# Decoder layer with self-attention, cross-attention and a top-two mixture of experts

A Trainium2 kernel in raw Bass, and a series of changes to it. Each change is traced through the code, then its result is given.

The kernel runs 3 layers of 16 steps, two sequences per step, as 48 items whose pieces are sorted by time into `ORDER`; each engine works through its own kinds in that order. PE does projections, scores, value products, transposes and experts into PSUM, ACT and DVE split FP32 values into high and low parts and evacuate PSUM, and Pool adds the output bias to the residual in `X` and computes the remainders of the query and key splits. SP loads inputs and weights and stacks the bf16 query and key parts into `QS` and `KS`, where two extra rows carry the negative row maximum into the scores. The activations stay in `X`, and splits, stacks, values, probabilities and four work banks are rotated. Counting semaphores order every producer and consumer across engines, and also the dependent steps within DVE.

## The inputs

The reference program's inputs, by name, type and shape:

~~~text
x: float32 [32, 128, 256]
ctx_1024: float32 [32, 128, 256]
mask_1x1xSxS2_ik0: int32 [1, 1, 128, 128]
L0_attn_W_qkv: float32 [256, 768]
L0_attn_b_qkv: float32 [768]
L0_attn_W_proj: float32 [256, 256]
L0_attn_b_proj: float32 [256]
L0_xattn_wq: float32 [256, 256]
L0_xattn_bq: float32 [256]
L0_xattn_wk: float32 [256, 256]
L0_xattn_bk: float32 [256]
L0_xattn_wv: float32 [256, 256]
L0_xattn_bv: float32 [256]
L0_xattn_wo: float32 [256, 256]
L0_xattn_bo: float32 [256]
L0_ffn_W_qkv: float32 [256, 768]
L0_ffn_b_qkv: float32 [768]
L0_ffn_W_gate: float32 [256, 8]
L0_ffn_b_gate: float32 [8]
L0_ffn_W_experts: float32 [8, 256, 256]
L0_ffn_b_experts: float32 [8, 256]
~~~

## The kernel

This version passes the check below. Parts that the changes do not touch are left out, as marked.

~~~python
from contextlib import ExitStack
import concourse.bass as bass
from concourse import mybir
from concourse.alu_op_type import AluOpType as ALU
ACT = mybir.ActivationFunctionType
F32 = mybir.dt.float32
F32R = mybir.dt.float32r
BF16 = mybir.dt.bfloat16
U32 = mybir.dt.uint32
AX = mybir.AxisListType
P = 128
D = 256
H = 16
DH = D // H
E = 8
B = 32
PB = 2
TOK = PB * P
NSTEP = B // PB
NL = 3
NITEM = NL * NSTEP
C = D // P
HC = H // C
QUAD = 32
SCALE = DH ** -0.5
EPS = 1e-5
MASKED = -(2.0 ** 100)
PAIRS = H // 2
VG = D + E
PARTS = 3
Q_PART = [0, 1, 0, 1, 2, 0]
K_PART = [0, 0, 1, 1, 0, 2]
ROWS = DH * len(Q_PART)
COPIES = [3, 2, 1]
MAX_PARTS = 2
RB_V = [0, 2 * D, 4 * D]
RB_O = [D, 3 * D]
RB_COLS = 4 * D + VG
PERIOD = [16.0, 17.0, 23.0]
def spaced(first, gap, count=PAIRS):
    return [first + gap * j for j in range(count)]
def plan(gap, s1, s2, proj, v, tail):
    return {
        "q": [proj], "qe": [proj + 1.5], "qh": [proj + 2.3], "qr": [proj + 2.9], "qm": [proj + 4.1],
        "ql": [proj + 4.7], "qs": [proj + 2.8, proj + 4.6, proj + 5.9],
        "k": [proj + 1.6], "ke": [proj + 3.1], "kh": [proj + 4.5], "kr": [proj + 5.9], "km": [proj + 7.1],
        "kl": [proj + 7.7], "ks": [proj + 5.0, proj + 7.6, proj + 8.9],
        "v": [v], "ve": [v + 1.5],
        "s1": spaced(s1, gap), "max": spaced(s1 + 0.7, gap),
        "nm": [s1 + 7 * gap + 1.5], "maxt": [s1 + 7 * gap + 2.0], "mt": [s1 + 7 * gap + 2.3],
        "ml": [s1 + 7 * gap + 2.8],
        "s2": spaced(s2, gap), "exp": spaced(s2 + 0.8, gap),
        "pv": [s2 + 2 * gap + 0.5, s2 + 4 * gap + 0.5, s2 + 6 * gap + 0.5, s2 + 8 * gap],
        "za": [s2 + 4 * gap + 1.5, s2 + 8 * gap + 1.0],
        "zT": [s2 + 5 * gap + 0.5, tail], "z": [s2 + 5 * gap + 1.2, tail + 0.7],
    }
TIMES = [
    {**plan(2.0, -25.0, -3.0, -39.9, -17.9, 15.0),
     "in": [-52.0], "xr": [-32.0], "xh": [-44.0], "xl": [-43.0], "res": [-14.0],
     "zt": [17.1], "zh": [17.6], "zl": [18.2], "out": [19.5], "sum": [21.0], "rs": [22.0], "norm": [23.2]},
    {**plan(2.1, -26.5, -3.0, -41.4, -19.0, 16.0),
     "in": [-55.0], "ch": [-49.0], "cl": [-48.4], "xt": [-46.0], "xh": [-45.4], "xl": [-44.4], "res": [-14.0],
     "zt": [18.1], "zh": [18.6], "zl": [19.2], "out": [20.5], "sum": [22.0], "rs": [23.0], "norm": [24.2]},
    {**plan(2.875, -34.0, -5.5, -50.0, -20.0, 18.6),
     "v": [-20.0, -18.8], "ve": [-18.4, -17.2],
     "xt": [-54.0], "xh": [-53.4], "xl": [-52.6],
     "gexp": [-16.4], "gtop": [-15.8], "gateT": [-12.0], "cbt": [-11.5], "bias": [-10.2], "eb": [-9.4],
     "expert": spaced(-6.4, 2.875), "combine": spaced(-4.6, 2.875), "zadd": [11.5, 20.0],
     "stat": [20.6], "rs": [21.6], "norm": [22.8], "store": [23.5]},
]
PIECES = ["qk1", "vo1", "qk2", "vg2", "e0", "e1", "e2", "e3"]
PIECE_TIMES = [(20.0, 50.0, 52.0), (54.0, 82.0, 84.0), (90.0, 114.0, 116.0), (120.0, 146.0, 148.0),
               (150.0, 178.0, 180.0), (182.0, 210.0, 212.0), (270.0, 300.0, 302.0), (304.0, 332.0, 334.0)]
def starts():
    first = [0.0]
    for l in range(1, NL):
        end, gaps = first[-1] + PERIOD[l - 1] * (NSTEP - 1), [PERIOD[l - 1]]
        for kind in TIMES[l]:
            if kind in TIMES[l - 1]:
                gaps.append(max(TIMES[l - 1][kind]) - min(TIMES[l][kind]) + 0.1)
        first.append(end + max(gaps))
    return first
FIRST_BASE = starts()
def base(n):
    l, p = divmod(n, NSTEP)
    return FIRST_BASE[l] + p * PERIOD[l]
def layer(n):
    return n // NSTEP
def turn(n):
    return n % NSTEP + 1
ORDER = sorted([(base(n) + t, kind, n, part) for n in range(NITEM)
# ... lines 92 to 94 left out
WHEN = {(kind, n, part): t for t, kind, n, part in ORDER}
def in_turn(kind):
    return {piece: j for j, piece in enumerate((n, part) for _, k, n, part in ORDER if k == kind)}
TURN = {kind: in_turn(kind) for kind in {k for _, k, _, _ in ORDER}}
# ... lines 99 to 102 left out
READER = {("xt", 0): ("xl", 0), ("q", 0): ("qe", 0), ("k", 0): ("ke", 0), ("v", 0): ("ve", 0), ("v", 1): ("ve", 1),
# ... lines 104 to 107 left out
WORK_BANKS = 4
def assign_banks():
    bank, before = {}, {}
    free_at, last = [-1e9] * WORK_BANKS, [None] * WORK_BANKS
    for t, kind, n, part in ORDER:
        if (kind, part) not in READER:
            continue
        j = min(range(WORK_BANKS), key=lambda i: free_at[i])
        assert free_at[j] <= t, (kind, n, part, t, free_at)
        bank[(kind, n, part)], before[(kind, n, part)] = j, last[j]
        reader, rpart = READER[(kind, part)]
        free_at[j], last[j] = WHEN[(reader, n, rpart)] + 0.01, (kind, n, part)
    return bank, before
BANK, BANK_BEFORE = assign_banks()
SPLIT_SLOTS = 3
def split_slot(name, n):
    l, p = divmod(n, NSTEP)
    if l == 1:
        return 2 if name == "x" else (p + 1) % 2
    return (p if l == 0 else 2 - p) % SPLIT_SLOTS
def last_reader(name, n):
    if layer(n) == 2:
        return "expert", n, E - 1
    return ("q" if layer(n) == 1 and name == "x" else "v"), n, 0
SPLIT_BEFORE = {}
_last = {}
for _, _kind, _n, _ in ORDER:
    if _kind in ("xh", "ch"):
        _use = (_kind[0], _n)
        SPLIT_BEFORE[_use] = _last.get(split_slot(*_use))
        assert SPLIT_BEFORE[_use] is None or WHEN[last_reader(*SPLIT_BEFORE[_use])] < WHEN[(_kind, _n, 0)], _use
        _last[split_slot(*_use)] = _use
STACKS = 3
VALUES = 2
PROBS = 3
def decoder(nc, t, out):
    with ExitStack() as stack:
        def sb(name, shape, dt=F32):
            return stack.enter_context(nc.sbuf_tensor(name, shape, dt))
        def sem(name):
            return stack.enter_context(nc.semaphore(name))
        def bufs(name, n, shape, dt=F32):
            return [sb(f"{name}{j}", shape, dt) for j in range(n)]
        X = sb("x_all", [P, B, D])
        IN = bufs("in_t", 2, [P, C, TOK])
        SH = bufs("split_hi", SPLIT_SLOTS, [P, C, TOK], F32R)
        SL = bufs("split_lo", SPLIT_SLOTS, [P, C, TOK], F32R)
        ZH = sb("z_hi", [P, C, TOK], F32R)
        ZL = sb("z_lo", [P, C, TOK], F32R)
        FULL = {x: sb(f"{x}_full", [P, C, TOK]) for x in "qk"}
        PART = {x: sb(f"{x}_parts", [P, PARTS, C, TOK], BF16) for x in "qk"}
        QS = bufs("q_stack", STACKS, [P, HC, C, TOK], BF16)
        KS = bufs("k_stack", STACKS, [P, HC, C, TOK], BF16)
        VA = bufs("v_ones", VALUES, [P, PB, H, QUAD])
        NM = bufs("neg_max", 2, [P, PB, H])
        NMB = sb("neg_max_parts", [P, PB, MAX_PARTS, HC, C], BF16)
        MT = bufs("neg_max_t", 2, [MAX_PARTS * H, TOK], BF16)
        PR = bufs("probs", PROBS, [P, PB, 2, P])
        ZA = bufs("z_aug", 2, [P, 4, P])
        Z = bufs("z", 2, [P, PB, PAIRS, DH])
        RZ = bufs("z_recip", 2, [P, PB, 4, 2])
        ST = sb("bn_stats", [P, NL, PB, 6])
        MV = sb("mean_var", [P, NL, PB, 2])
        VE = sb("var_eps", [P, NL, PB])
        RS = sb("rstd", [P, NL, PB])
        GL = sb("gate_logits", [P, PB, E])
        GN = sb("gate_neg_max", [P, PB])
        GE = sb("gate_exp", [P, PB, E])
        GS = sb("gate_sum", [P, PB])
        GR = sb("gate_recip", [P, PB])
        GP = sb("gate_probs", [P, PB, E])
        GT = sb("gate_top", [P, PB, 8])
        GI = sb("gate_index", [P, PB, 8], U32)
        GF = sb("gate_index_f", [P, PB, 8])
        G1 = sb("combine_first", [P, PB, E])
        G2 = sb("combine_second", [P, PB, E])
        CB = bufs("combine", 2, [P, PB, QUAD])
        CBT = sb("combine_t", [QUAD, TOK])
# ... lines 186 to 188 left out
        WHE, WLE = sb("w_hi_experts", [P, C, 4 * D], F32R), sb("w_lo_experts", [P, C, 4 * D], F32R)
        WH, WL = [WH0, WH1, WH2], [WL0, WL1, WL2]
        STAGE = sb("stage", [P, C, 2 * D])
        IDB = sb("ident_b", [P, P], BF16)
        CONST = sb("consts", [P, 3 * P + E])
        IDF = CONST[:, 0:P]
        IOTA = CONST[:, 3 * P:3 * P + E]
        MQ = bufs("mask_qk", 2, [P, P], BF16)
        MK = bufs("mask_kq", 2, [P, P], BF16)
        RB = sb("row_bias", [P, RB_COLS])
        COLB = sb("col_bias", [P, NL, 2, C])
        QBI = sb("q_bias_scaled", [P, NL, C])
        EB = sb("expert_bias", [E, D])
        NHALF = sb("minus_half", [P, PB])
        EPSC = sb("epsilon", [P, PB])
        SPARE = sb("spare", [P, 1])
        SM = [stack.enter_context(nc.psum_tensor(f"max_scores{i}", [P, PB, 2, P], F32)) for i in range(2)]
        SS = [stack.enter_context(nc.psum_tensor(f"scores{i}", [P, PB, 2, P], F32)) for i in range(2)]
        WB = [stack.enter_context(nc.psum_tensor(f"work{i}", [P, 512], F32)) for i in range(WORK_BANKS)]
# ... lines 208 to 233 left out
        vector_link = sem("vector_link")
        def count(kind, n, part=0):
            return TURN[kind][(n, part)] + 1
        def bank_read(eng, kind, n, part):
            reader, rpart = READER[(kind, part)]
            done = {"xl": xl_done, "qe": full_done["q"], "ke": full_done["k"], "ve": v_done[part % PB], "mt": mt_done,
                    "za": za_done[rpart % 2], "z": z_done[rpart % 2], "zl": zl_done, "sum": sum_done, "cbt": gt_done,
                    "eb": eb_done, "combine": e_done}[reader]
            once = reader in ("za", "z") or (reader, rpart) == ("ve", 0)
            eng.wait_ge(done, n + 1 if once else turn(n) if reader == "ve" else count(reader, n, rpart))
        def bank(kind, n, part=0):
            return WB[BANK[(kind, n, part)]]
        def split_free(eng, name, n):
            use = SPLIT_BEFORE[(name, n)]
            if use is None:
                return
            kind, m, part = last_reader(*use)
            done = {"expert": e_psum, "q": psum["q"], "v": v_psum[0]}[kind]
            eng.wait_ge(done, count(kind, m, part) if kind == "expert" else m + 1)
        def pair(n):
            p = n % NSTEP
            return X[:, PB * p:PB * (p + 1), :]
        piece_to = {"qk1": (WH1, WL1, 0, 2 * D), "vo1": (WH1, WL1, 2 * D, 2 * D),
                    "qk2": (WH2, WL2, 0, 2 * D), "vg2": (WH2, WL2, 2 * D, VG),
                    "e0": (WHE, WLE, 0, 2 * D), "e1": (WHE, WLE, 2 * D, 2 * D),
                    "e2": (WH0, WL0, 0, 2 * D), "e3": (WH0, WL0, 2 * D, 2 * D)}
        def expert_weights(e):
            hi, lo, o, _ = piece_to[f"e{e // 2}"]
            return hi, lo, o + e % 2 * D
        FIRST = [s[:, :, :, :].rearrange("p h c t -> p (h c t)").bitcast(F32)[:, 0:C * 2 * D].rearrange("p (c n) -> p c n", c=C)
                 for s in (QS[STACKS - 1], KS[STACKS - 1])]
        MASKS = STAGE[:, :, :].rearrange("p c n -> p (c n)")
        MI, MF = MASKS[:, 0:2 * P].bitcast(mybir.dt.int32), MASKS[:, 2 * P:4 * P]
        CONSTS = 5
# ... lines 268 to 270 left out
        def _(sp):
            sp.dma_start(FIRST[0], t["qk0"]).then_inc(first_loaded[0], 16)
            sp.dma_start(IN[0][:, :, :], t["xt"][0]).then_inc(in_loaded[0], 16)
            sp.dma_start(COLB[:, :, :, :].rearrange("p l q c -> p (l q c)"), t["cols"]).then_inc(const_loaded, 16)
            sp.dma_start(CONST[:, :], t["consts"]).then_inc(const_loaded, 16)
            sp.dma_start(IN[1][:, :, :], t["xt"][1]).then_inc(in_loaded[1], 16)
            sp.dma_start(FIRST[1], t["vo0"]).then_inc(first_loaded[1], 16)
            sp.dma_start(MI, t["masks"]).then_inc(const_loaded, 16)
            sp.dma_start(RB[:, :], t["rows"]).then_inc(const_loaded, 16)
            sp.dma_start(EB[:, :], t["eb"]).then_inc(const_loaded, 16)
            ones = t["ones"].bitcast(BF16)
            for j in range(STACKS):
                if j == STACKS - 1:
                    sp.wait_ge(first_lo, 2)
                sp.dma_start(KS[j][ROWS:ROWS + MAX_PARTS, :, :, :].rearrange("r h c t -> r (h c t)"),
                             ones).then_inc(ones_loaded, 16)
            def load_in(n, part):
                if n < 2:
                    return
                m = n - 2
                sp.wait_ge(xl_done if m < NSTEP else cl_done, turn(m))
                sp.dma_start(IN[n % 2][:, :, :], t["xt" if n < NSTEP else "ct"][n % NSTEP]).then_inc(in_loaded[n % 2], 16)
            def load_rows(n, part):
                if n >= 4:
                    sp.wait_ge(x_loaded[n % 4], 16 * (n // 4))
                sp.dma_start(pair(n), t["x"][n]).then_inc(x_loaded[n % 4], 16)
            def stack_rows(x, n, k):
                if n >= STACKS and k == 0:
                    sp.wait_ge(score_psum, S2_TURN[(n - STACKS, PAIRS - 1)] + 1)
                sp.wait_ge((hi_done, mid_done, low_done)[k][x], n + 1)
                for j, part in enumerate(Q_PART if x == "q" else K_PART):
                    if part == k:
                        sp.dma_start((QS if x == "q" else KS)[n % STACKS][DH * j:DH * (j + 1), :, :, :],
                                     PART[x][:, k, :, :]).then_inc(stacked[(x, k)], 16)
            def q_stack(n, k):
                stack_rows("q", n, k)
            def k_stack(n, k):
                stack_rows("k", n, k)
            def max_load(n, part):
                sp.wait_ge(mt_done, n + 1)
                sp.dma_start(QS[n % STACKS][ROWS:ROWS + MAX_PARTS, :, :, :], MT[n % 2][:, :]).then_inc(max_stacked[n % 2], 16)
            def store(n, part):
                sp.wait_ge(norm_done, n + 1)
                if turn(n) > 2:
                    sp.wait_ge(out_stored[n % 2], 16 * ((turn(n) - 1) // 2))
                sp.dma_start(out[n % NSTEP], pair(n)).then_inc(out_stored[n % 2], 16)
            def load_piece(j, part):
                if j:
                    sp.wait_ge(w_lo_done, j)
                else:
                    sp.wait_ge(setup_v, 1)
                width = piece_to[PIECES[j]][3]
                sp.dma_start(STAGE[:, :, 0:width], t[PIECES[j]]).then_inc(w_loaded, 16)
# ... lines 324 to 328 left out
            for j in range(2):
                sp.wait_ge(out_stored[j], 16 * NSTEP // 2)
            sp.wait_ge(const_loaded, 16 * CONSTS)
            sp.wait_ge(ones_loaded, 16 * STACKS)
        @block.tensor
        def _(pe):
            def mine(kind, n, part=0):
                m = BANK_BEFORE[(kind, n, part)]
                if m is not None:
                    bank_read(pe, *m)
                return bank(kind, n, part)
            def three_pass(dst, lhs_h, lhs_l, rhs_h, rhs_l):
                for c in range(C):
                    for k, (a, b) in enumerate(((lhs_h, rhs_h), (lhs_h, rhs_l), (lhs_l, rhs_h))):
                        mm = pe.matmul(dst, a(c), b(c), start=(c == 0 and k == 0), stop=(c == C - 1 and k == 2))
                return mm
            def transpose_x(n, part):
                pe.wait_ge(norm_done, n - NSTEP + 1)
                dst, src = mine("xt", n), pair(n)
                for b in range(PB):
                    for c in range(C):
                        mm = pe.transpose(dst[:, c * TOK + b * P:c * TOK + (b + 1) * P],
                                          src[:, b, c * P:(c + 1) * P], IDF)
                mm.then_inc(xt_psum, 1)
            def source(n):
                s = split_slot("c" if layer(n) == 1 else "x", n)
                return SH[s], SL[s]
            def feature_major(x, n, hi, lo):
# ... lines 357 to 362 left out
                for h in range(C):
                    mm = three_pass(dst[:, h * TOK:(h + 1) * TOK],
                                    lambda c: WH[l][:, c, off + h * P:off + (h + 1) * P],
                                    lambda c: WL[l][:, c, off + h * P:off + (h + 1) * P],
                                    lambda c: hi[:, c, :], lambda c: lo[:, c, :])
                mm.then_inc(psum[x], 1)
            def q(n, part):
                pe.wait_ge(xl_done, n + 1)
                s = split_slot("x", n)
                feature_major("q", n, SH[s], SL[s])
            def k(n, part):
                if layer(n) == 1:
                    pe.wait_ge(cl_done, turn(n))
                feature_major("k", n, *source(n))
            def v(n, b):
# ... lines 378 to 380 left out
                elif turn(n) == 1:
                    pe.wait_ge(w_lo_done, PIECES.index("vo1" if l == 1 else "vg2") + 1)
                dst, width = mine("v", n, b), VG if l == 2 else D
                for j in range(PB):
# ... lines 385 to 387 left out
                    mm = three_pass(dst[:, o:o + width], lambda c: hi[:, c, j * P:(j + 1) * P],
                                    lambda c: lo[:, c, j * P:(j + 1) * P],
                                    lambda c: WH[l][:, c, 2 * D:2 * D + width], lambda c: WL[l][:, c, 2 * D:2 * D + width])
                mm.then_inc(v_psum[b], 1)
            def head(stacks, n, h, b, rows):
                return stacks[n % STACKS][0:rows, h % HC, h // HC, b * P:(b + 1) * P]
            def max_scores(n, p):
# ... lines 395 to 404 left out
                for b in range(PB):
                    for h2 in range(2):
                        mm = pe.matmul(dst[:, b, h2, :], head(QS, n, 2 * p + h2, b, ROWS), head(KS, n, 2 * p + h2, b, ROWS),
                                       start=(b + h2 == 0), stop=(b + h2 == 2 and l == 2), skip_group_check=True)
                if l < 2:
                    mm = pe.matmul(dst[:, :, :, :], IDB[:, :], MQ[l][:, :].unsqueeze(1).to_broadcast([P, 2 * PB, P]),
                                   start=False, stop=True, skip_group_check=True)
                mm.then_inc(max_psum, 1)
            def transpose_max(n, part):
                pe.wait_ge(nm_done, n + 1)
                dst = mine("maxt", n)
                for b in range(PB):
                    mm = pe.transpose(dst[0:MAX_PARTS * H, b * P // 2:(b + 1) * P // 2].bitcast(BF16),
                                      NMB[:, b, :, :, :].rearrange("p k h c -> p (k h c)"), IDB[:, :])
                mm.then_inc(mt_psum, 1)
            def scores(n, p):
                l, g, rows = layer(n), S2_TURN[(n, p)], ROWS + MAX_PARTS
                if n == 0 and p == 0:
                    pe.wait_ge(ones_loaded, 16 * STACKS)
                if p == 0:
                    pe.wait_ge(max_stacked[n % 2], 16 * (n // 2 + 1))
                if g >= 2:
                    pe.wait_ge(probs_done, g - 1)
                dst = SS[g % 2]
                for b in range(PB):
                    for h2 in range(2):
                        mm = pe.matmul(dst[:, b, h2, :], head(KS, n, 2 * p + h2, b, rows), head(QS, n, 2 * p + h2, b, rows),
                                       start=(b + h2 == 0), stop=(b + h2 == 2 and l == 2), skip_group_check=True)
                if l < 2:
                    mm = pe.matmul(dst[:, :, :, :], IDB[:, :], MK[l][:, :].unsqueeze(1).to_broadcast([P, 2 * PB, P]),
                                   start=False, stop=True, skip_group_check=True)
                mm.then_inc(score_psum, 1)
            def values(n, j):
                l, f = layer(n), j // 2
                if j == 0:
                    for b in range(PB if l == 2 else 1):
                        pe.wait_ge(v_done[b], turn(n) if b else n + 1)
                dst = mine("pv", n, j) if j % 2 == 0 else bank("pv", n, 2 * f)
                pe.wait_ge(probs_done, S2_TURN[(n, 2 * j + 1)] + 1)
# ... lines 444 to 451 left out
            def z_tokens(n, f):
                pe.wait_ge(za_done[f], n + 1)
                dst = mine("zT", n, f)
                for p in range(4):
                    mm = pe.transpose(dst[:, p * P:(p + 1) * P], ZA[f][:, p, :], IDF)
                mm.then_inc(z_psum[f], 1)
# ... lines 458 to 475 left out
            def gate_t(n, part):
                pe.wait_ge(combine_done, turn(n))
                dst = mine("gateT", n)
                for b in range(PB):
                    mm = pe.transpose(dst[0:QUAD, b * P:(b + 1) * P], CB[n % 2][:, b, :], IDF)
                mm.then_inc(gt_psum, 1)
            def expert_bias(n, part):
                pe.wait_ge(gt_done, turn(n))
                dst = mine("bias", n)
                for b in range(PB):
                    mm = pe.matmul(dst[:, b * D:(b + 1) * D], CBT[0:E, b * P:(b + 1) * P], EB[:, :], start=True, stop=True)
                mm.then_inc(eb_psum, 1)
            def expert(n, e):
                if turn(n) == 1 and e % 2 == 0:
                    pe.wait_ge(w_lo_done, PIECES.index(f"e{e // 2}") + 1)
                (hi, lo), (wh, wl, o), dst = source(n), expert_weights(e), mine("expert", n, e)
                for b in range(PB):
                    mm = three_pass(dst[:, b * D:(b + 1) * D],
                                    lambda c: hi[:, c, b * P:(b + 1) * P], lambda c: lo[:, c, b * P:(b + 1) * P],
                                    lambda c: wh[:, c, o:o + D], lambda c: wl[:, c, o:o + D])
                mm.then_inc(e_psum, 1)
            work = {"xt": transpose_x, "q": q, "k": k, "v": v, "s1": max_scores, "maxt": transpose_max, "s2": scores,
                    "pv": values, "zT": z_tokens, "zt": z_transposed, "out": out_proj, "gateT": gate_t,
# ... lines 499 to 503 left out
        def _(act):
# ... lines 505 to 511 left out
            def piece_high(j, part):
                hi, _, o, width = piece_to[PIECES[j]]
                act.wait_ge(w_loaded, 16 * (j + 1))
                if PIECES[j] == "e2":
                    act.wait_ge(o_psum, NSTEP)
                act.activation(hi[:, :, o:o + width], STAGE[:, :, 0:width], ACT.Copy).then_inc(w_hi_done, 1)
            def x_high(n, part):
# ... lines 519 to 526 left out
                else:
                    act.wait_ge(xt_psum, n - NSTEP + 1)
                    act.activation(dst[:, :, :].rearrange("p c t -> p (c t)"), bank("xt", n)[:, :], ACT.Copy).then_inc(xh_done, 1)
            def c_high(n, part):
                split_free(act, "c", n)
                act.wait_ge(in_loaded[n % 2], 16 * (n // 2 + 1))
                act.activation(SH[split_slot("c", n)][:, :, :], IN[n % 2][:, :, :], ACT.Copy).then_inc(ch_done, 1)
            def full(x, n):
                l, src, dst = layer(n), bank(x, n), FULL[x]
                act.wait_ge(psum[x], n + 1)
                if n:
                    act.wait_ge(low_done[x], n)
# ... lines 539 to 546 left out
            def high(x, n):
                act.wait_ge(full_done[x], n + 1)
                if n:
                    act.wait_ge(stacked[(x, 0)], 16 * COPIES[0] * n)
                act.activation(PART[x][:, 0, :, :], FULL[x][:, :, :], ACT.Copy).then_inc(hi_done[x], 1)
            def middle(x, n):
                act.wait_ge(rest_done[x], n + 1)
                if n:
                    act.wait_ge(stacked[(x, 1)], 16 * COPIES[1] * n)
                act.activation(PART[x][:, 1, :, :], FULL[x][:, :, :], ACT.Copy).then_inc(mid_done[x], 1)
            def q_full(n, part):
                full("q", n)
            def k_full(n, part):
                full("k", n)
            def q_high(n, part):
                high("q", n)
            def k_high(n, part):
                high("k", n)
            def q_middle(n, part):
                middle("q", n)
            def k_middle(n, part):
                middle("k", n)
            def gate_exps(n, part):
                act.wait_ge(gate_max, turn(n))
                for b in range(PB):
                    ins = act.activation(GE[:, b, :], GL[:, b, :], ACT.Exp, bias=GN[:, b:b + 1], accum_out=GS[:, b:b + 1])
                ins.then_inc(gate_exp, 1)
            def max_t(n, part):
                if n >= 2:
                    act.wait_ge(max_stacked[n % 2], 16 * (n // 2))
                act.wait_ge(mt_psum, n + 1)
                act.activation(MT[n % 2][:, :], bank("maxt", n)[0:MAX_PARTS * H, 0:P].bitcast(BF16), ACT.Copy).then_inc(mt_done, 1)
            def probs(n, p):
                g = S2_TURN[(n, p)]
                act.wait_ge(score_psum, g + 1)
                if g >= PROBS:
                    m = S2_PIECE[g - PROBS]
                    act.wait_ge(pv_psum, PV_TURN[(m[0], m[1] // 2)] + 1)
                act.activation(PR[g % PROBS][:, :, :, :], SS[g % 2][:, :, :, :], ACT.Exp).then_inc(probs_done, 1)
            def z_aug(n, f):
                act.wait_ge(pv_psum, PV_TURN[(n, 2 * f + 1)] + 1)
                act.activation(ZA[f][:, :, :].rearrange("p k q -> p (k q)"), bank("pv", n, 2 * f)[:, :],
                               ACT.Copy).then_inc(za_done[f], 1)
            def z_high(n, part):
                act.wait_ge(zt_psum, n + 1)
                act.activation(ZH[:, :, :].rearrange("p c t -> p (c t)"), bank("zt", n)[:, :], ACT.Copy).then_inc(zh_done, 1)
            work = {"whi": piece_high, "xh": x_high, "ch": c_high, "qe": q_full, "ke": k_full, "qh": q_high, "kh": k_high,
                    "qm": q_middle, "km": k_middle, "gexp": gate_exps, "mt": max_t, "exp": probs, "za": z_aug, "zh": z_high}
# ... lines 595 to 598 left out
        def _(dve):
            own = [0]
            linked = [0]
            def setup_link(ins):
                own[0] += 1
                ins.then_inc(dve_setup, 1)
                dve.wait_ge(dve_setup, own[0])
            def carry(s, value):
                dve.wait_ge(s, value)
                dve.memset(SPARE[:, :], 0.0)
            def link(ins, carried=False):
                linked[0] += 1
                ins.then_inc(vector_link, 1)
                if carried:
                    carry(vector_link, linked[0])
                else:
                    dve.wait_ge(vector_link, linked[0])
            def first_low(j):
                dve.wait_ge(first_hi, j + 1)
                o = j * 2 * D
                dve.tensor_tensor(WL0[:, :, o:o + 2 * D], FIRST[j], WH0[:, :, o:o + 2 * D].bitcast(F32),
                                  ALU.subtract).then_inc(first_lo, 1)
            def x_low(n, part):
                l = layer(n)
                split_free(dve, "x", n)
                dve.wait_ge(xh_done, n + 1)
                s = split_slot("x", n)
                if l == 0:
                    dve.tensor_tensor(SL[s][:, :, :], IN[n % 2][:, :, :], SH[s][:, :, :].bitcast(F32),
                                      ALU.subtract).then_inc(xl_done, 1)
                else:
                    dve.tensor_tensor(SL[s][:, :, :].rearrange("p c t -> p (c t)"), bank("xt", n)[:, :],
                                      SH[s][:, :, :].rearrange("p c t -> p (c t)").bitcast(F32),
                                      ALU.subtract).then_inc(xl_done, 1)
            first_low(0)
            x_low(0, 0)
            dve.wait_ge(const_loaded, 16 * CONSTS)
            setup_link(dve.tensor_scalar(QBI[:, :, :], COLB[:, :, 0, :], SCALE, None, ALU.mult))
            dve.tensor_copy(IDB[:, :], CONST[:, 0:P])
            dve.tensor_scalar(MQ[0][:, :], CONST[:, P:2 * P], -MASKED, MASKED, ALU.mult, ALU.add)
            dve.tensor_scalar(MK[0][:, :], CONST[:, 2 * P:3 * P], -MASKED, MASKED, ALU.mult, ALU.add)
            setup_link(dve.tensor_copy(MF, MI))
            dve.tensor_scalar(MQ[1][:, :], MF[:, 0:P], 0.0, MASKED, ALU.is_equal, ALU.mult)
            dve.tensor_scalar(MK[1][:, :], MF[:, P:2 * P], 0.0, MASKED, ALU.is_equal, ALU.mult)
            dve.memset(NHALF[:, :], -0.5)
            dve.memset(EPSC[:, :], EPS)
# ... lines 645 to 650 left out
            def piece_low(j, part):
                hi, lo, o, width = piece_to[PIECES[j]]
                dve.wait_ge(w_hi_done, j + 1)
                dve.tensor_tensor(lo[:, :, o:o + width], STAGE[:, :, 0:width], hi[:, :, o:o + width].bitcast(F32),
                                  ALU.subtract).then_inc(w_lo_done, 1)
            def x_low_later(n, part):
                if n:
                    x_low(n, part)
            def c_low(n, part):
                split_free(dve, "c", n)
                dve.wait_ge(ch_done, turn(n))
                s = split_slot("c", n)
                dve.tensor_tensor(SL[s][:, :, :], IN[n % 2][:, :, :], SH[s][:, :, :].bitcast(F32),
                                  ALU.subtract).then_inc(cl_done, 1)
            def v(n, b):
                l, src, dst = layer(n), bank("v", n, b), VA[n % VALUES]
                dve.wait_ge(v_psum[b], turn(n) if b else n + 1)
                if n >= VALUES and b == 0:
                    dve.wait_ge(pv_psum, PV_TURN[(n - VALUES, 3)] + 1)
# ... lines 670 to 678 left out
                if l == 2 and b == 1:
                    dve.wait_ge(v_done[1], turn(n))
                    dve.tensor_reduce(GN[:, :], GL[:, :, :], AX.X, ALU.max, negate=True).then_inc(gate_max, 1)
            def gate_top(n, part):
                cb = CB[n % 2]
                dve.wait_ge(gate_exp, turn(n))
                link(dve.reciprocal(GR[:, :], GS[:, :]))
                for b in range(PB):
                    ins = dve.tensor_scalar(GP[:, b, :], GE[:, b, :], GR[:, b:b + 1], None, ALU.mult)
                link(ins, carried=True)
                for b in range(PB):
                    ins = dve.max(GT[:, b, :], GP[:, b, :])
                link(ins, carried=True)
                for b in range(PB):
                    ins = dve.max_index(GI[:, b, :], GT[:, b, :], GP[:, b, :])
                link(ins)
                link(dve.tensor_copy(GF[:, :, :], GI[:, :, :]))
                for b in range(PB):
                    dve.tensor_scalar(G1[:, b, :], IOTA, GF[:, b, 0:1], GT[:, b, 0:1], ALU.is_equal, ALU.mult)
                    ins = dve.tensor_scalar(G2[:, b, :], IOTA, GF[:, b, 1:2], GT[:, b, 1:2], ALU.is_equal, ALU.mult)
                link(ins)
                dve.tensor_tensor(cb[:, :, 0:E], G1[:, :, :], G2[:, :, :], ALU.add).then_inc(combine_done, 1)
            def row_max(n, p):
                g = S1_TURN[(n, p)]
                dve.wait_ge(max_psum, g + 1)
                dve.tensor_reduce(NM[n % 2][:, :, 2 * p:2 * p + 2], SM[g % 2][:, :, :, :], AX.X, ALU.max,
                                  negate=True).then_inc(max_read, 1)
            def max_parts(n, part):
                if n:
                    dve.wait_ge(mt_psum, n)
                dve.wait_ge(max_read, S1_TURN[(n, PAIRS - 1)] + 1)
                maxima = NM[n % 2][:, :, :].rearrange("p b (c h) -> p b h c", c=C)
                link(dve.tensor_copy(NMB[:, :, 0, :, :], maxima))
                dve.tensor_tensor(NMB[:, :, 1, :, :], maxima, NMB[:, :, 0, :, :], ALU.subtract).then_inc(nm_done, 1)
            def z_tokens(n, f):
                l = layer(n)
                if n and layer(n - 1) < 2:
                    dve.wait_ge(zt_psum, n)
                dve.wait_ge(z_psum[f], n + 1)
                src = bank("zT", n, f)[:, :].rearrange("q (p b h d) -> q p b h d", p=4, b=PB, h=2)
                for b in range(PB):
                    ins = dve.reciprocal(RZ[f][:, b, :, :].unsqueeze(3), src[:, :, b, :, DH:DH + 1])
                link(ins)
                for b in range(PB):
                    ins = dve.tensor_tensor(Z[f][:, b, :, :].rearrange("q (p h) d -> q p h d", p=4), src[:, :, b, :, 0:DH],
                                            RZ[f][:, b, :, :].unsqueeze(3).to_broadcast([P, 4, 2, DH]), ALU.mult)
                ins.then_inc(z_done[f], 1)
            def z_low(n, part):
                dve.wait_ge(zh_done, n + 1)
                dve.tensor_tensor(ZL[:, :, :].rearrange("p c t -> p (c t)"), bank("zt", n)[:, :],
                                  ZH[:, :, :].rearrange("p c t -> p (c t)").bitcast(F32),
                                  ALU.subtract).then_inc(zl_done, 1)
# ... lines 731 to 738 left out
            def out_sum(n, part):
                l, x = layer(n), pair(n).rearrange("p b d -> p (b d)")
                dve.wait_ge(o_psum, n + 1)
                dve.wait_ge(res_done, n + 1)
                dve.tensor_tensor(x, bank("out", n)[:, :], x, ALU.add).then_inc(sum_done, 1)
                dve.wait_ge(sum_done, n + 1)
                statistics(n)
            def normalise(n, part):
                l, x = layer(n), pair(n)
                dve.wait_ge(rs_done, n + 1)
                for b in range(PB):
                    ins = dve.tensor_scalar(x[:, b, :], x[:, b, :], MV[:, l, b, 0:1], RS[:, l, b:b + 1],
                                            ALU.subtract, ALU.mult)
                ins.then_inc(norm_done, 1)
            def gate_t(n, part):
                dve.wait_ge(gt_psum, turn(n))
                dve.tensor_copy(CBT[:, :], bank("gateT", n)[0:QUAD, 0:TOK]).then_inc(gt_done, 1)
            def expert_bias(n, part):
                x = pair(n).rearrange("p b d -> p (b d)")
                dve.wait_ge(eb_psum, turn(n))
                dve.tensor_tensor(x, bank("bias", n)[:, :], x, ALU.add).then_inc(eb_done, 1)
            def combine(n, e):
                x, src = pair(n), bank("expert", n, e)
                dve.wait_ge(e_psum, count("expert", n, e))
                if e:
                    dve.wait_ge(e_done, count("combine", n, e - 1))
                else:
                    dve.wait_ge(eb_done, turn(n))
                for f in range(2):
                    if WHEN[("zadd", n, f)] < WHEN[("combine", n, e)]:
                        dve.wait_ge(zadd_done[f], turn(n))
                for b in range(PB):
                    ins = dve.scalar_tensor_tensor(out=x[:, b, :], in0=src[:, b * D:(b + 1) * D],
                                                   scalar=CB[n % 2][:, b, e:e + 1], in1=x[:, b, :],
                                                   op0=ALU.mult, op1=ALU.add)
                ins.then_inc(e_done, 1)
            def z_add(n, f):
                x = pair(n)[:, :, f * P:(f + 1) * P]
                dve.wait_ge(z_done[f], n + 1)
                last = max((WHEN[("combine", n, g)], g) for g in range(E)
                           if WHEN[("combine", n, g)] < WHEN[("zadd", n, f)])[1]
                dve.wait_ge(e_done, count("combine", n, last))
                dve.tensor_tensor(x, x, Z[f][:, :, :, :].rearrange("p b h d -> p b (h d)"), ALU.add).then_inc(zadd_done[f], 1)
            def moe_statistics(n, part):
                dve.wait_ge(e_done, count("combine", n, E - 1))
                for f in range(2):
                    dve.wait_ge(zadd_done[f], turn(n))
                statistics(n)
            work = {"wlo": piece_low, "xl": x_low_later, "cl": c_low, "ve": v, "gtop": gate_top, "max": row_max,
# ... lines 788 to 793 left out
        def _(pool):
# ... lines 795 to 798 left out
            def rest(x, n):
                pool.wait_ge(hi_done[x], n + 1)
                pool.tensor_tensor(FULL[x][:, :, :], FULL[x][:, :, :], PART[x][:, 0, :, :],
                                   ALU.subtract).then_inc(rest_done[x], 1)
            def lowest(x, n):
                if n:
                    pool.wait_ge(stacked[(x, 2)], 16 * COPIES[2] * n)
                pool.wait_ge(mid_done[x], n + 1)
                pool.tensor_tensor(PART[x][:, 2, :, :], FULL[x][:, :, :], PART[x][:, 1, :, :],
                                   ALU.subtract).then_inc(low_done[x], 1)
            def q_rest(n, part):
                rest("q", n)
            def k_rest(n, part):
                rest("k", n)
            def q_low(n, part):
                lowest("q", n)
            def k_low(n, part):
                lowest("k", n)
            def residual(n, part):
# ... lines 818 to 820 left out
                else:
                    pool.wait_ge(xt_psum, n - NSTEP + 1)
                for b in range(PB):
                    ins = pool.tensor_tensor(x[:, b, :], x[:, b, :], RB[:, RB_O[l]:RB_O[l] + D], ALU.add)
                ins.then_inc(res_done, 1)
            def rstd(n, part):
                l = layer(n)
                pool.wait_ge(mv_done, n + 1)
                pool.tensor_tensor(VE[:, l, :], MV[:, l, :, 1], EPSC[:, :], ALU.add).then_inc(ve_done, 1)
                pool.wait_ge(ve_done, n + 1)
                pool.tensor_tensor(RS[:, l, :], VE[:, l, :], NHALF[:, :], ALU.pow).then_inc(rs_done, 1)
# ... lines 832 to 835 left out
def kernel(x, ctx_1024, mask_1x1xSxS2_ik0, L0_attn_W_qkv, L0_attn_b_qkv, L0_attn_W_proj, L0_attn_b_proj,
# ... lines 837 to 841 left out
    def a(v):
        return np.asarray(v)
    def feature_order(m):
        return m.reshape(m.shape[:-1] + (C, HC, DH)).swapaxes(-1, -2).reshape(m.shape)
    def weight(*cols):
        m = np.concatenate(cols, axis=1)
        return np.ascontiguousarray(m.reshape(C, P, m.shape[1]).transpose(1, 0, 2))
    def features(v):
        v = a(v).reshape(NSTEP, PB, P, C, P)
        return np.ascontiguousarray(v.transpose(0, 4, 3, 1, 2).reshape(NSTEP, P, C, TOK))
    consts = np.concatenate([np.eye(P), np.tril(np.ones((P, P))), np.triu(np.ones((P, P))),
                             np.tile(np.arange(E), (P, 1))], axis=1).astype(np.float32)
# ... lines 854 to 862 left out
    arrays = {
        "x": np.ascontiguousarray(a(x).reshape(NSTEP, PB, P, D).transpose(0, 2, 1, 3)),
        "xt": features(x), "ct": features(ctx_1024),
        "masks": np.ascontiguousarray(np.concatenate([mask, mask.T], axis=1)),
        "qk0": weight(feature_order(w0[:, :D]), feature_order(w0[:, D:2 * D])), "vo0": weight(w0[:, 2 * D:], a(L0_attn_W_proj)),
        "qk1": weight(feature_order(a(L0_xattn_wq).T), feature_order(a(L0_xattn_wk).T)),
        "vo1": weight(a(L0_xattn_wv).T, a(L0_xattn_wo).T),
        "qk2": weight(feature_order(w2[:, :D]), feature_order(w2[:, D:2 * D])),
        "vg2": weight(w2[:, 2 * D:], a(L0_ffn_W_gate)),
        "eb": a(L0_ffn_b_experts), "rows": rows, "cols": cols, "consts": consts,
        "ones": np.full((MAX_PARTS, HC * C * TOK // 2), 0x3F803F80, np.uint32).view(np.float32),
    }
    for j in range(E // 2):
        arrays[f"e{j}"] = weight(ex[2 * j], ex[2 * j + 1])
    nc = bacc.Bacc("TRN2", target_bir_lowering=False, num_devices=1)
    t = {n: nc.dram_tensor(f"in_{n}", v.shape, mybir.dt.from_np(v.dtype), kind="ExternalInput").ap()
         for n, v in arrays.items()}
    out = nc.dram_tensor("out_0", (B, P, D), F32, kind="ExternalOutput").ap()
    decoder(nc, t, out.rearrange("(n b) s d -> n s b d", b=PB))
    r = run_bass_kernel_spmd(nc, [{f"in_{n}": v for n, v in arrays.items()}], core_ids=[0])
    return r.results[0]["out_0"]
~~~

## The check

Each version is built for the chip and then run in the instruction-level simulator with its race detector on. The run must end, and the outputs must be finite and agree with the reference within bounds. A version can fail by a data race (a PSUM bank conflict among them), a semaphore race, a deadlock, NaN or inf, wrong values, a read of memory that it has not written, or a refusal by the build. The simulator fills memory that was never written with NaN and refuses most reads of bytes that still belong to an earlier tile.

## Change 1, to the kernel above

~~~diff
--- before.py
+++ after.py
@@ -65,7 +65,7 @@
      "v": [-20.0, -18.8], "ve": [-18.4, -17.2],
      "xt": [-54.0], "xh": [-53.4], "xl": [-52.6],
      "gexp": [-16.4], "gtop": [-15.8], "gateT": [-12.0], "cbt": [-11.5], "bias": [-10.2], "eb": [-9.4],
-     "expert": spaced(-6.4, 2.875), "combine": spaced(-4.6, 2.875), "zadd": [11.5, 20.0],
+     "expert": spaced(-4.4, 2.875), "combine": spaced(-2.6, 2.875), "zadd": [11.5, 20.0],
      "stat": [20.6], "rs": [21.6], "norm": [22.8], "store": [23.5]},
 ]
 PIECES = ["qk1", "vo1", "qk2", "vg2", "e0", "e1", "e2", "e3"]
@@ -123,19 +123,14 @@
 def split_slot(name, n):
     l, p = divmod(n, NSTEP)
     if l == 1:
-        return 2 if name == "x" else (p + 1) % 2
-    return (p if l == 0 else 2 - p) % SPLIT_SLOTS
-def last_reader(name, n):
-    if layer(n) == 2:
-        return "expert", n, E - 1
-    return ("q" if layer(n) == 1 and name == "x" else "v"), n, 0
+        return 2 if name == "x" else p % 2
+    return p % SPLIT_SLOTS
 SPLIT_BEFORE = {}
 _last = {}
 for _, _kind, _n, _ in ORDER:
     if _kind in ("xh", "ch"):
         _use = (_kind[0], _n)
         SPLIT_BEFORE[_use] = _last.get(split_slot(*_use))
-        assert SPLIT_BEFORE[_use] is None or WHEN[last_reader(*SPLIT_BEFORE[_use])] < WHEN[(_kind, _n, 0)], _use
         _last[split_slot(*_use)] = _use
 STACKS = 3
 VALUES = 2
@@ -159,7 +154,7 @@
         QS = bufs("q_stack", STACKS, [P, HC, C, TOK], BF16)
         KS = bufs("k_stack", STACKS, [P, HC, C, TOK], BF16)
         VA = bufs("v_ones", VALUES, [P, PB, H, QUAD])
-        NM = bufs("neg_max", 2, [P, PB, H])
+        NM = sb("neg_max", [P, PB, H])
         NMB = sb("neg_max_parts", [P, PB, MAX_PARTS, HC, C], BF16)
         MT = bufs("neg_max_t", 2, [MAX_PARTS * H, TOK], BF16)
         PR = bufs("probs", PROBS, [P, PB, 2, P])
@@ -247,9 +242,13 @@
             use = SPLIT_BEFORE[(name, n)]
             if use is None:
                 return
-            kind, m, part = last_reader(*use)
-            done = {"expert": e_psum, "q": psum["q"], "v": v_psum[0]}[kind]
-            eng.wait_ge(done, count(kind, m, part) if kind == "expert" else m + 1)
+            m = use[1]
+            if layer(m) == 2:
+                eng.wait_ge(e_psum, count("expert", m, E - 1))
+            elif layer(m) == 1 and use[0] == "x":
+                eng.wait_ge(psum["q"], m + 1)
+            else:
+                eng.wait_ge(v_psum[0], m + 1)
         def pair(n):
             p = n % NSTEP
             return X[:, PB * p:PB * (p + 1), :]
@@ -701,13 +700,13 @@
             def row_max(n, p):
                 g = S1_TURN[(n, p)]
                 dve.wait_ge(max_psum, g + 1)
-                dve.tensor_reduce(NM[n % 2][:, :, 2 * p:2 * p + 2], SM[g % 2][:, :, :, :], AX.X, ALU.max,
+                dve.tensor_reduce(NM[:, :, 2 * p:2 * p + 2], SM[g % 2][:, :, :, :], AX.X, ALU.max,
                                   negate=True).then_inc(max_read, 1)
             def max_parts(n, part):
                 if n:
                     dve.wait_ge(mt_psum, n)
                 dve.wait_ge(max_read, S1_TURN[(n, PAIRS - 1)] + 1)
-                maxima = NM[n % 2][:, :, :].rearrange("p b (c h) -> p b h c", c=C)
+                maxima = NM[:, :, :].rearrange("p b (c h) -> p b h c", c=C)
                 link(dve.tensor_copy(NMB[:, :, 0, :, :], maxima))
                 dve.tensor_tensor(NMB[:, :, 1, :, :], maxima, NMB[:, :, 0, :, :], ALU.subtract).then_inc(nm_done, 1)
             def z_tokens(n, f):
@@ -764,9 +763,6 @@
                     dve.wait_ge(e_done, count("combine", n, e - 1))
                 else:
                     dve.wait_ge(eb_done, turn(n))
-                for f in range(2):
-                    if WHEN[("zadd", n, f)] < WHEN[("combine", n, e)]:
-                        dve.wait_ge(zadd_done[f], turn(n))
                 for b in range(PB):
                     ins = dve.scalar_tensor_tensor(out=x[:, b, :], in0=src[:, b * D:(b + 1) * D],
                                                    scalar=CB[n % 2][:, b, e:e + 1], in1=x[:, b, :],
@@ -877,7 +873,7 @@
     nc = bacc.Bacc("TRN2", target_bir_lowering=False, num_devices=1)
     t = {n: nc.dram_tensor(f"in_{n}", v.shape, mybir.dt.from_np(v.dtype), kind="ExternalInput").ap()
          for n, v in arrays.items()}
-    out = nc.dram_tensor("out_0", (B, P, D), F32, kind="ExternalOutput").ap()
-    decoder(nc, t, out.rearrange("(n b) s d -> n s b d", b=PB))
+    out = nc.dram_tensor("out_0", (NSTEP, P, PB, D), F32, kind="ExternalOutput").ap()
+    decoder(nc, t, out)
     r = run_bass_kernel_spmd(nc, [{f"in_{n}": v for n, v in arrays.items()}], core_ids=[0])
-    return r.results[0]["out_0"]
+    return np.ascontiguousarray(r.results[0]["out_0"].transpose(0, 2, 1, 3)).reshape(B, P, D)
~~~

The change delays the layer-2 `expert` and `combine` times, renumbers `split_slot` without its assertion, makes `NM` one buffer, drops the `zadd_done` waits in `combine`, and stores the output step-major. Two things are to be checked: whether every `split_free` wait names a reader that PE can reach while the waiting engine stands still, and whether each `combine` reads `X` after any earlier `z_add` has written it.

In `starts()` the largest gap before layer 1 is `PERIOD[0]`, so `base(15)` is 240 and `base(16)` is 256. Item 15's `x` takes slot 15 % 3 = 0 at 196, and item 16's `c` takes slot 0 % 2 = 0 at 207. `split_free` therefore makes ACT at 207 and DVE at 207.6 wait for `v_psum[0]` to reach 16, which PE's `v` of item 15 at 222.1 supplies.

Behind DVE's `cl` of item 16 stand item 12's second `z` (207.7), which would raise `z_done[1]`, and item 14's `nm` (214.5). PE has item 14's `maxt` at 215, and its `pe.wait_ge(nm_done, n + 1)` needs 15. PE cannot pass to `v` without DVE, and DVE cannot pass `cl` without `v`: the circle is closed.

`z_add` 0 at 11.5 precedes `combine` 5 at 11.775, which now waits only on `e_psum` and `e_done`, so `X` is unguarded there. The single `NM` is also overwritten at 230.2 before item 15's `nm` at 230.5. Both faults lie after 207.6, so the deadlock comes first.

Verdict: it deadlocks.

Result: the version deadlocked.

~~~text
DeadlockException: Deadlock detected!
simulate(): machine quiescent with 11 timeline(s) still parked — deadlock:
  Core 0: DVE waits for PE, PE waits for DVE.
  Core 0: DVE is stuck at I-16781 (EventSemaphore, just before kernel.py:662): v_psum_0 (Sem145) is 15 and must be >= 16. PE I-4517 (Matmult, kernel.py:342) would add 1, but comes 166 instructions after I-4322, where PE is stuck; 32 more instructions would add to it.
  Core 0: PE is stuck at I-4322 (EventSemaphore, just before kernel.py:463): z_done_1 (Sem162) is 12 and must be >= 13. DVE I-16795 (TensorTensor, kernel.py:722) would add 1, but comes 10 instructions after I-16781, where DVE is stuck; 35 more instructions would add to it.
[cut]
~~~

## Change 2, to the kernel above

~~~diff
--- before.py
+++ after.py
@@ -877,7 +877,7 @@
     nc = bacc.Bacc("TRN2", target_bir_lowering=False, num_devices=1)
     t = {n: nc.dram_tensor(f"in_{n}", v.shape, mybir.dt.from_np(v.dtype), kind="ExternalInput").ap()
          for n, v in arrays.items()}
-    out = nc.dram_tensor("out_0", (B, P, D), F32, kind="ExternalOutput").ap()
-    decoder(nc, t, out.rearrange("(n b) s d -> n s b d", b=PB))
+    out = nc.dram_tensor("out_0", (NSTEP, P, PB, D), F32, kind="ExternalOutput").ap()
+    decoder(nc, t, out)
     r = run_bass_kernel_spmd(nc, [{f"in_{n}": v for n, v in arrays.items()}], core_ids=[0])
-    return r.results[0]["out_0"]
+    return np.ascontiguousarray(r.results[0]["out_0"].transpose(0, 2, 1, 3)).reshape(B, P, D)
~~~

The change declares the output tensor as `(NSTEP, P, PB, D)`, passes it to `decoder` without a rearrange, and restores the batch-major order on the host. Two things are to be checked: whether `out[n % NSTEP]` has the same axis order as `pair(n)` in `store`, and whether the host's `transpose(0, 2, 1, 3)` and `reshape` put each sequence at its batch index.

`pair(n)` is `X[:, PB * p:PB * (p + 1), :]`, with axes of 128 tokens, 2 sequences and 256 features. The rearrange `"(n b) s d -> n s b d"` gave `out[n % NSTEP]` those same axes. The new tensor is declared (16, 128, 2, 256), so indexing its first axis leaves (128, 2, 256) with no rearrange. `store` thus copies token to token, sequence to sequence and feature to feature; each partition fills 2 x 256 x 4 = 2 KiB in a row. Its `norm_done` wait at `n + 1` is untouched, and 16 stores put 8 x 16 = 128 on each `out_stored[j]`, which is the final `16 * NSTEP // 2`.

On the host, `transpose(0, 2, 1, 3)` turns (16, 128, 2, 256) into (16, 2, 128, 256). The reshape to (32, 128, 256) joins the first two axes, so step n and sequence b land at index 2n + b. The input `x` was cut by `reshape(NSTEP, PB, P, D)` under the same rule and loaded into `pair(n)`, so every sequence returns to its own batch index.

Verdict: it passes the check.

Result: the version passed the check.

## Change 3, on top of change 2

~~~diff
--- before.py
+++ after.py
@@ -159,7 +159,7 @@
         QS = bufs("q_stack", STACKS, [P, HC, C, TOK], BF16)
         KS = bufs("k_stack", STACKS, [P, HC, C, TOK], BF16)
         VA = bufs("v_ones", VALUES, [P, PB, H, QUAD])
-        NM = bufs("neg_max", 2, [P, PB, H])
+        NM = sb("neg_max", [P, PB, H])
         NMB = sb("neg_max_parts", [P, PB, MAX_PARTS, HC, C], BF16)
         MT = bufs("neg_max_t", 2, [MAX_PARTS * H, TOK], BF16)
         PR = bufs("probs", PROBS, [P, PB, 2, P])
@@ -701,13 +701,13 @@
             def row_max(n, p):
                 g = S1_TURN[(n, p)]
                 dve.wait_ge(max_psum, g + 1)
-                dve.tensor_reduce(NM[n % 2][:, :, 2 * p:2 * p + 2], SM[g % 2][:, :, :, :], AX.X, ALU.max,
+                dve.tensor_reduce(NM[:, :, 2 * p:2 * p + 2], SM[g % 2][:, :, :, :], AX.X, ALU.max,
                                   negate=True).then_inc(max_read, 1)
             def max_parts(n, part):
                 if n:
                     dve.wait_ge(mt_psum, n)
                 dve.wait_ge(max_read, S1_TURN[(n, PAIRS - 1)] + 1)
-                maxima = NM[n % 2][:, :, :].rearrange("p b (c h) -> p b h c", c=C)
+                maxima = NM[:, :, :].rearrange("p b (c h) -> p b h c", c=C)
                 link(dve.tensor_copy(NMB[:, :, 0, :, :], maxima))
                 dve.tensor_tensor(NMB[:, :, 1, :, :], maxima, NMB[:, :, 0, :, :], ALU.subtract).then_inc(nm_done, 1)
             def z_tokens(n, f):
@@ -764,9 +764,6 @@
                     dve.wait_ge(e_done, count("combine", n, e - 1))
                 else:
                     dve.wait_ge(eb_done, turn(n))
-                for f in range(2):
-                    if WHEN[("zadd", n, f)] < WHEN[("combine", n, e)]:
-                        dve.wait_ge(zadd_done[f], turn(n))
                 for b in range(PB):
                     ins = dve.scalar_tensor_tensor(out=x[:, b, :], in0=src[:, b * D:(b + 1) * D],
                                                    scalar=CB[n % 2][:, b, e:e + 1], in1=x[:, b, :],
~~~

The change replaces the two `NM` buffers with one and removes from `combine` the waits on `zadd_done` for each `z_add` scheduled earlier. Two things are to be checked: whether `max_parts` has read all of an item's maxima from `NM` before `row_max` writes the next item's, for every consecutive pair of items, and whether `combine` reads `X` only after an earlier `z_add` has finished writing it.

`starts()` gives `base(15)` = 240 and `base(16)` = 256. Item 15's last `max` is at 229.7 and its `nm` at 240 - 9.5 = 230.5. Item 16 belongs to layer 1, and its first `max` is at 256 - 26.5 + 0.7 = 230.2. So on DVE `row_max(16, 0)` comes before `max_parts(15)`, and with a single `NM` it writes columns 0 and 1 that still hold item 15's maxima. `max_parts(15)` waits for `max_read` at 16 x 8 = 128; the overwriting reduce is increment 129, so its copy into `NMB` reads `NM` with that write unordered. Inside layer 0 the order of issue holds, since the next item's first `max` is at -8.3 against `nm` at -9.5, but the layer boundary breaks it.

The second place is faulty too. `z_add` 0 at 11.5 falls between `combine` 5 (9.775) and `combine` 6 (12.65). Both it and `combine` 6 wait for `combine` 5's `e_done`, and `z_add` raises only `zadd_done[0]`. That happens in layer 2, so the race on `NM` is met first.

Verdict: it fails with a data race.

Result: the version failed with a data race.

~~~text
RaceCondition: Single-core race (core 0)
READ(neg_max) without proper synchronization with prior op WRITE(neg_max) which is DVE instruction #468, but this READ is only synchronized with DVE instructions through #467.
Prior Instruction I-16880 : DVE TensorReduce wait:S[max_psum]>=129 out=[dt.float32@neg_max_set:[[32, 128], [16, 2], [1, 2]]] in=[dt.float32@max_scores0_set:[[512, 128], [128, 4], [1, 128]]] op=AluOpType.max axis=AxisListType.X negate=True  update:S[max_read]++1
Current Instruction I-16883 : DVE TensorCopy wait:S[max_read]>=128 out=[dt.bfloat16@neg_max_parts_set:[[64, 128], [32, 2], [1, 16]]] in=[dt.float32@neg_max_set:[[32, 128], [16, 2], [1, 8], [8, 2]]]  update:S[vector_link]++1
~~~

## Change 4, on top of change 2

~~~diff
--- before.py
+++ after.py
@@ -420,7 +420,7 @@
             def scores(n, p):
                 l, g, rows = layer(n), S2_TURN[(n, p)], ROWS + MAX_PARTS
                 if n == 0 and p == 0:
-                    pe.wait_ge(ones_loaded, 16 * STACKS)
+                    pe.wait_ge(const_loaded, 16 * CONSTS)
                 if p == 0:
                     pe.wait_ge(max_stacked[n % 2], 16 * (n // 2 + 1))
                 if g >= 2:
@@ -632,7 +632,7 @@
                                       ALU.subtract).then_inc(xl_done, 1)
             first_low(0)
             x_low(0, 0)
-            dve.wait_ge(const_loaded, 16 * CONSTS)
+            dve.wait_ge(const_loaded, 16 * 5)
             setup_link(dve.tensor_scalar(QBI[:, :, :], COLB[:, :, 0, :], SCALE, None, ALU.mult))
             dve.tensor_copy(IDB[:, :], CONST[:, 0:P])
             dve.tensor_scalar(MQ[0][:, :], CONST[:, P:2 * P], -MASKED, MASKED, ALU.mult, ALU.add)
~~~

The change makes the first `scores` call wait on `const_loaded` instead of `ones_loaded`, and writes the literal 5 for `CONSTS` in the DVE's setup wait. Two things are to be checked: whether the DMAs that write `ones` into each `KS[j]` are complete before `scores` reads those rows, and whether `16 * 5` on `const_loaded` stands for all the loads that the DVE's setup reads.

SP issues the three ones DMAs before any `stack_rows` DMA. A `stack_rows` DMA takes 128 source partitions into 16 destination partitions, so it runs on 16 engines. The Trainium skill's page "DMA: Bandwidth & Descriptors" states that an engine's semaphore increment lands only after every earlier write from that engine. In `ORDER`, ACT runs `qh` of item 1 (-21.6), where `high` waits for `stacked[("q", 0)]` at 16 x 3 = 48, before `mt` of item 0 (-8.7). That `mt` raises `mt_done`, `max_load` waits for it, and `scores(0, 0)` waits for `max_stacked[0]` at 16. The full 48 spans all engines, so the ones rows have landed when PE reads `KS`. SP's closing wait on `ones_loaded` at 48 still covers those increments.

Five loads raise `const_loaded` by 16 each: `cols`, `consts`, `masks`, `rows` and `eb`, 80 in all. `CONSTS` is 5, so `16 * 5` is the complete sum. DVE's reads of `COLB`, `CONST` and `MI` come after that wait, and PE's new wait asks for the same 80.

Verdict: it passes the check.

Result: the version passed the check.

## Change 5, on top of change 2

~~~diff
--- before.py
+++ after.py
@@ -764,9 +764,6 @@
                     dve.wait_ge(e_done, count("combine", n, e - 1))
                 else:
                     dve.wait_ge(eb_done, turn(n))
-                for f in range(2):
-                    if WHEN[("zadd", n, f)] < WHEN[("combine", n, e)]:
-                        dve.wait_ge(zadd_done[f], turn(n))
                 for b in range(PB):
                     ins = dve.scalar_tensor_tensor(out=x[:, b, :], in0=src[:, b * D:(b + 1) * D],
                                                    scalar=CB[n % 2][:, b, e:e + 1], in1=x[:, b, :],
~~~

The change removes from `combine` the loop that waits on `zadd_done[f]` for each `z_add` of the item that `WHEN` places earlier. Two things are to be checked: whether a `combine` that follows a `z_add` in `ORDER` still reads `X` only after that write has completed, and whether `moe_statistics` reads `X` after all the `combine` and `z_add` updates of the item.

In layer 2 the `combine` times are -4.6 + 2.875e, so e = 5 is at 9.775 and e = 6 at 12.65. `zadd` 0 at 11.5 lies between them on DVE. `z_add` picks `last` = 5, waits for that `e_done` count, adds `Z[0]` into columns 0 to 127 of both sequences of `X`, and raises only `zadd_done[0]`. `combine` 6 then reads all 256 columns of `x[:, b, :]`. Its remaining waits are `e_psum` and `e_done` at the count of `combine` 5, the same value `z_add` waited for, so neither covers the write made in between.

Issue order on DVE does not fill the gap: the Trainium skill's page "VectorE: DVE Perf Modes" says that the DRAIN does not make a same-engine read-after-write safe, and reports stale columns. The read of `X` races with the `z_add` write.

`moe_statistics` is sound by itself: it waits for `e_done` of `combine` 7 and for both `zadd_done[f]` at `turn(n)`. It comes too late to order `combine` 6.

Verdict: it fails with a data race.

Result: the version failed with a data race.

~~~text
RaceCondition: Single-core race (core 0)
READ(x_all) without proper synchronization with prior op WRITE(x_all) which is DVE instruction #1082, but this READ is only synchronized with DVE instructions through #1079.
Prior Instruction I-18049 : DVE TensorTensor wait:S[e_done]>=6 out=[dt.float32@x_all_set:[[8192, 128], [256, 2], [1, 128]]] in=[dt.float32@x_all_set:[[8192, 128], [256, 2], [1, 128]], dt.float32@z0_set:[[256, 128], [1, 256]]] op=AluOpType.add  update:S[zadd_done0]++1
[cut]
~~~
